# A change to a kernel

A Trainium2 kernel in raw Bass. Each change is traced through the code before it is run; then its result is given, and at the end why.

## The inputs

From the reference program:

~~~python
kernel_name = 'mk_macaron_d1_jaxref_r8_90a7e0'
_drawn_inputs = setup_inputs
def setup_inputs(seed: int=0):
    np.random.seed(seed)
    _w = jnp.asarray
    def _L0_attn_setup():
        import jax, jax.numpy as jnp
        import numpy as np
        N_HEAD = 16
        EPS = 1e-05
        ROPE_BASE = 10000.0
        key = jax.random.key(seed)
        ks = jax.random.split(key, 6)
        B, T, C = (2, 256, 128)
        s = 0.02
        return {'x': jax.random.normal(ks[0], (B, T, C), dtype=jnp.float32), 'wq': jax.random.normal(ks[1], (C, C), dtype=jnp.float32) * s, 'wk': jax.random.normal(ks[2], (C, C), dtype=jnp.float32) * s, 'wv': jax.random.normal(ks[3], (C, C), dtype=jnp.float32) * s, 'wproj': jax.random.normal(ks[4], (C, C), dtype=jnp.float32) * s, 'g_rms': jnp.ones((C // N_HEAD,), dtype=jnp.float32)}
    _L0_attn_in = _L0_attn_setup()
    def _L0_ffn_setup():
        import jax, jax.numpy as jnp
        import numpy as np
        D_MODEL, D_FF, N_EXP = (128, 512, 8)
        key = jax.random.key(seed)
        ks = jax.random.split(key, 8)
        s = lambda fan_in: 1.0 / np.sqrt(fan_in)
        x = jax.random.normal(ks[0], (4, 256, D_MODEL), dtype=jnp.float32)
        Wr = jax.random.uniform(ks[1], (N_EXP, D_MODEL), jnp.float32, -s(D_MODEL), s(D_MODEL))
        br = jax.random.uniform(ks[2], (N_EXP,), jnp.float32, -s(D_MODEL), s(D_MODEL))
        W1 = jax.random.uniform(ks[3], (N_EXP, D_FF, D_MODEL), jnp.float32, -s(D_MODEL), s(D_MODEL))
        b1 = jax.random.uniform(ks[4], (N_EXP, D_FF), jnp.float32, -s(D_MODEL), s(D_MODEL))
        W2 = jax.random.uniform(ks[5], (N_EXP, D_MODEL, D_FF), jnp.float32, -s(D_FF), s(D_FF))
        b2 = jax.random.uniform(ks[6], (N_EXP, D_MODEL), jnp.float32, -s(D_FF), s(D_FF))
        return {'x': x, 'Wr': Wr, 'br': br, 'W1': W1, 'b1': b1, 'W2': W2, 'b2': b2}
    _L0_ffn_in = _L0_ffn_setup()
    _d = {'L0_attn_x': _L0_attn_in['x'], 'L0_attn_wq': _L0_attn_in['wq'], 'L0_attn_wk': _L0_attn_in['wk'], 'L0_attn_wv': _L0_attn_in['wv'], 'L0_attn_wproj': _L0_attn_in['wproj'], 'L0_attn_g_rms': _L0_attn_in['g_rms'], 'L0_ffn_Wr': _L0_ffn_in['Wr'], 'L0_ffn_br': _L0_ffn_in['br'], 'L0_ffn_W1': _L0_ffn_in['W1'], 'L0_ffn_b1': _L0_ffn_in['b1'], 'L0_ffn_W2': _L0_ffn_in['W2'], 'L0_ffn_b2': _L0_ffn_in['b2']}
    _x0 = _d['L0_attn_x']
    _d['L0_attn_x'] = jax.random.normal(jax.random.fold_in(jax.random.key(seed), 1), (16, 256, 128), dtype=_x0.dtype)
    del _x0
    return _d
def setup_inputs(seed=0):
    import zlib
    import numpy as np
    out = dict(_drawn_inputs(seed))
    spreads = {'L0_attn_g_rms': (1.0, 0.6)}
    factors = {'L0_attn_wq': 6.196, 'L0_attn_wk': 8.0, 'L0_attn_wv': 5.443, 'L0_attn_wproj': 5.307}
    for name, (base, spread) in spreads.items():
        noise = np.random.default_rng([zlib.crc32(name.encode()), seed]).standard_normal(out[name].shape)
        drawn = base * np.exp(spread * noise) if base else spread * noise
        out[name] = jnp.asarray(drawn.astype(out[name].dtype))
    for name, factor in factors.items():
        out[name] = (out[name] * factor).astype(out[name].dtype)
    return out
~~~

## The kernel

This version passes the check below. Parts that the changes do not touch are left out, as marked.

~~~python
import concourse.bass as bass
from concourse import mybir
from contextlib import ExitStack
import numpy as np
P = 128
SEQ_TILES = 2
N_SEQ = 16
N_TILES = N_SEQ * SEQ_TILES
T = SEQ_TILES * P
N_HEAD = 16
HD = P // N_HEAD
N_EXP = 8
# ... lines 13 to 15 left out
S_TILES = N_TILES + N_EXP - 1
# ... lines 17 to 21 left out
R_XS = 15
FIRST_XS = 7
R_WS = 3
R_YS = 6
# ... lines 26 to 53 left out
               32: (12,), 33: (13,), 34: (14,), 35: (15,)}
N_LOT = 1 + N_CHUNK
ROW = P + 3
ROW_STEP = P + 16
CAP = N_TILES * P + P
R_X2 = 15
ROUTE_LOTS = ((0, 12), (12, 20), (20, 26), (26, 32))
LAST_LOT = len(ROUTE_LOTS) - 1
POOL_NORM_AT = {32: 0, 45: 1}
POOL_LOGITS_AT = {35: 0, 48: 1}
# ... lines 64 to 72 stand in the diff
STORE_AT.update({n: (2 * n - 98, 2 * n - 97) for n in range(55, 59)})
STORE_AT.update({n: (2 * n - 100, 2 * n - 99) for n in range(60, 63)})
TABLE_AT = 60
# ... lines 76 to 81 stand in the diff
LAST = {"norm": 3, "inverse": 5, "logits": 5, "hot": 6, "seen": 7, "rank": 9, "place": 8,
        "ends": 9, "gaps": 10, "experts": 11, "offsets": 12}
XN_AT = {-20: 0, -16: 1, -10: 2, -8: 3, -2: 4}
GATHER_STEP = [0, 1, 2, 3, 4, 5, 6, 9, 10, 13, 14, 17, 18, 21, 22, 25]
def program(nc, x, wqkvT, wpT, g_rms, wrT, br, w1T, b1, w2T, b2,
            ident, before, ones, expert_rank, tile_start, rope_cos, rope_sin, out):
    F32, F32R, I32, BF16 = mybir.dt.float32, mybir.dt.float32r, mybir.dt.int32, mybir.dt.bfloat16
    ALU, ACT, AX = mybir.AluOpType, mybir.ActivationFunctionType, mybir.AxisListType.X
    ds = bass.ds
    rows = nc.dram_tensor("rows", [N_TILES * P, ROW_STEP], F32).ap()
    slots = nc.dram_tensor("slots", [N_EXP * CAP + P, ROW], F32).ap()
# ... lines 93 to 98 left out
    with ctx:
# ... lines 100 to 103 left out
        def sem(name):
            return ctx.enter_context(nc.semaphore(name))
# ... lines 106 to 108 left out
        Sent = sb("Sent", [P, ROW])
# ... lines 110 to 121 left out
        I = sb("I", [P, P])
# ... lines 123 to 186 left out
        Xs2 = AtCol[:].rearrange("p b d i -> p (b d i)").bitcast(F32)[:, 0:R_X2 * ROW].rearrange("p (u r) -> p u r", r=ROW)
        Xr = sb("Xr", [P, 2, P])
        Pt = sb("Pt", [P, 2, GH, SEQ_TILES, T])
        Xs = Pt[:].rearrange("p u h c t -> p (u h c t)")[:, 0:R_XS * ROW].rearrange("p (u x) -> p u x", x=ROW)
# ... lines 191 to 196 left out
        Ys = sb("Ys", [P, R_YS, P])
# ... lines 198 to 206 left out
        Zero = sb("Zero", [P, HD])
# ... lines 208 to 218 left out
        PS = pb("PS", [P, 8, 512])
# ... lines 220 to 227 left out
        lgT_ps = sem("lgT_ps")
# ... lines 229 to 247 left out
        x2_in = [sem(f"x2_in{u}") for u in range(R_X2)]
# ... lines 249 to 258 left out
        totals_ready = sem("totals_ready")
        after_ready = sem("after_ready")
        counts_ps = sem("counts_ps")
        slots_ready = sem("slots_ready")
        at_col = sem("at_col")
        at_tile = sem("at_tile")
        ids_ready = sem("ids_ready")
        tok_ps = sem("tok_ps")
        tok_ready = sem("tok_ready")
        rows_out = sem("rows_out")
        b1_ps = sem("b1_ps")
        b1_ready = sem("b1_ready")
        b2_ps = sem("b2_ps")
        b2_ready = sem("b2_ready")
        xs_in = [sem(f"xs_in{u}") for u in range(R_XS)]
        ws_ready = sem("ws_ready")
        xsT_ps = sem("xsT_ps")
        xsT_ready = sem("xsT_ready")
        bs_ready = sem("bs_ready")
        xb_ready = sem("xb_ready")
        h_ps = sem("h_ps")
        hA_ready = sem("hA_ready")
        hB_ready = sem("hB_ready")
        y_ps = sem("y_ps")
        y_ready = sem("y_ready")
        copied = sem("copied")
        y_kept = [sem(f"y_kept{u}") for u in range(R_YS)]
        y_out = [sem(f"y_out{u}") for u in range(R_YS)]
        mid_in = [None] + [sem(f"mid_in{i}") for i in range(1, N_LOT + 1)]
        lot_stats = sem("lot_stats")
        lot_terms = sem("lot_terms")
        xn_seq = sem("xn_seq")
        filled6 = sem("filled6")
        emptied6 = sem("emptied6")
        filled7 = sem("filled7")
        emptied7 = sem("emptied7")
        qkT_ps = sem("qkT_ps")
        qkT_ready = sem("qkT_ready")
        ss_sum = sem("ss_sum")
        ss_ready = sem("ss_ready")
        ln_ready = sem("ln_ready")
        rr_ready = sem("rr_ready")
# ... lines 301 to 311 left out
        const_done = sem("const_done")
        block = ctx.enter_context(nc.Block())
        N_ALL = N_SEQ * N_GRP
        N_CONST = 20
# ... lines 316 to 323 left out
        for j in range(GROUPS[1], N_TILES):
            GATHER_AT.setdefault(GATHER_STEP[j - GROUPS[1]], []).append(j)
# ... lines 326 to 378 left out
        def norm_seq(n, ahead=0):
            b = [b for b in range(N_SEQ) if n == N_GRP * b - (11 if b < 3 else 10) - ahead]
            return b[0] if b else -1
        def rank_bank(i):
            return bank_of("rank", i)
        def xt_bank(n):
            return n % 2 if n < SINGLE else 0
        def y_bank(n):
            return 6 + n % 2 if n < SINGLE else 1
        def tile_expert(k, t):
            return (Exp2I if k and t >= FULL else ExpI)[0:1, t:t + 1]
        def h_bank(n):
            return 4 if tail(n) else 2 + 2 * (n % 2)
        def relus(n):
            return n - min(max(n - TAIL_TILE, 0), S_TILES - TAIL_TILE)
        def tail(n):
            return TAIL_TILE <= n < S_TILES
        def count(first, n, u):
            return len([t for t in range(first, n + 1) if t % R_YS == u])
        @block.sync
        def _(sp):
            for dst, src in ((I, ident), (Wr, wrT)):
                sp.dma_start(dst[:], src).then_inc(turn_in, 16)
            for c in range(N_CHUNK):
                a, b = c * CH, (c + 1) * CH
                sp.dma_start(X[:, a:b, :], x_tiles[:, a:b, :]).then_inc(x_in[c], 16)
            for dst, src in ((Before, before), (Br, br.partition_broadcast(P)),
                             (Rank, expert_rank), (Start, tile_start.rearrange("a t -> (a t)").partition_broadcast(P))):
                sp.dma_start(dst[:], src).then_inc(route_in, 16)
            sp.dma_start(B1rows[:], b1.rearrange("(r p) -> r p", p=P)).then_inc(b1_in, 16)
            sp.dma_start(B2row, b2.unsqueeze(0)).then_inc(b2_in, 16)
            half = N_EXP * D_FF // 2
            sp.dma_start(W1[:, 0:half], w1T[:, 0:half]).then_inc(w1_in, 16)
            sp.wait_ge(const_done, N_CONST)
            sp.wait_ge(ln_shift, 1)
            for c in range(N_CHUNK):
                a, b = c * CH, (c + 1) * CH
                sp.dma_start(row_tiles[:, a:b, :], XX[:, a:b, :]).then_inc(rows_out, 16)
            sp.dma_start(W1[:, half:], w1T[:, half:]).then_inc(w1_in, 16)
            for a in (0, half):
                sp.dma_start(W2[:, a:a + half], w2T[:, a:a + half]).then_inc(w2_in, 16)
            def maxima_rows(b):
                sp.wait_ge(*emptied("nmaxT", b))
                for g in range(N_GRP):
                    sp.dma_start(QkT[SPLIT:P:32, (N_GRP * b + g) % R_QK, 0, :].bitcast(F32),
                                 NmaxT[g:P:32, b % 2, :].bitcast(F32)).then_inc(max_in[(N_GRP * b + g) % R_QK], 16)
            def late_loads():
                for dst, src in ((G8, g_rms.partition_broadcast(P)), (Cos, rope_cos), (Sin, rope_sin)):
                    sp.dma_start(dst[:], src).then_inc(rope_in, 16)
                sp.dma_start(Wqkv[:, 0:2 * P], wqkvT[:, 0:2 * P]).then_inc(rope_in, 16)
                sp.dma_start(Wqkv[:, 2 * P + N_EXP:3 * P + N_EXP], wqkvT[:, 2 * P:3 * P]).then_inc(rope_in, 16)
                for g in range(N_GRP):
                    for h in range(GH):
                        at = 2 * GH * HD * (g // 2) + 2 * HD * h + HD * (g % 2)
                        sp.dma_start(Wp[at:at + HD, 0:P], wpT[HD * (GH * g + h):HD * (GH * g + h + 1), :]).then_inc(wp_in, 16)
                sp.dma_start(slots[N_EXP * CAP:N_EXP * CAP + P, :], Sent[:]).then_inc(sent_out, 16)
            for s in range(S_TILES):
                sp.wait_ge(y_ready, s + 1)
                into = mid_first if s < SINGLE else mid_second if s < SECOND else mid
                sp.dma_start(into[s * P:(s + 1) * P, :], Ys[:, s % R_YS, :]).then_inc(y_kept[s % R_YS], 16)
                if s in COPY_TILE:
                    tiles, whole, more = ((SINGLE, mid_first, mid_second), (SECOND, mid_second, mid))[COPY_TILE[s]]
                    for u in range(R_YS):
                        sp.wait_ge(y_kept[u], 16 * count(0, tiles - 1, u))
                    if COPY_TILE[s]:
                        sp.wait_ge(copied, 16)
                    sp.dma_start(more[0:tiles * P, :], whole).then_inc(copied, 16)
                if s == NMAX_TILE:
                    maxima_rows(0)
                if s == LATE_LOADS:
                    late_loads()
            for b in range(1, N_SEQ):
                maxima_rows(b)
            def fetch_tile(t):
                n = S_TILES + t
                if t >= R_X2:
                    sp.wait_ge(y_out[(n - R_X2) % R_YS], 16 * count(S_TILES, n - R_X2, (n - R_X2) % R_YS))
                first = sp.value_load(OffI[0:1, t:t + 1], min_val=0, max_val=N_EXP * CAP)
                sp.dma_start(Xs2[:, t % R_X2, :], slots[ds(first, P), :]).then_inc(x2_in[t % R_X2], 16)
            sp.wait_ge(offs_ready, 1)
            for i in range(LAST_LOT):
                sp.wait_ge(lot_out[i], 16 * (ROUTE_LOTS[i][1] - ROUTE_LOTS[i][0]))
            for t in range(FULL):
                fetch_tile(t)
            sp.wait_ge(sent_ready, 1)
            for e in range(N_EXP):
                first = sp.value_load(SentI[0:1, e:e + 1], min_val=0, max_val=N_EXP * CAP - P)
                sp.dma_start(slots[ds(first, P), :], Sent[:]).then_inc(sent_out, 16)
            sp.wait_ge(offs_ready, 2)
            sp.wait_ge(sent_out, 16 * (N_EXP + 1))
            sp.wait_ge(lot_out[LAST_LOT], 16 * (ROUTE_LOTS[LAST_LOT][1] - ROUTE_LOTS[LAST_LOT][0]))
            for t in range(FULL, S_TILES):
                fetch_tile(t)
            for u in range(R_YS):
                sp.wait_ge(y_out[u], 16 * count(S_TILES, 2 * S_TILES - 1, u))
        @block.gpsimd
        def _(pool):
            nc.gpsimd.iota(Col[:], [[1, P], [0, 2]], channel_multiplier=0, allow_small_or_imprecise_dtypes=True).then_inc(const_done, 1)
            nc.gpsimd.iota(Tile[:], [[1, S_TILES], [0, 2]], channel_multiplier=0, allow_small_or_imprecise_dtypes=True).then_inc(const_done, 1)
            nc.gpsimd.memset(XX[:, :, ROW:ROW_STEP], 0.0).then_inc(const_done, 1)
            nc.gpsimd.iota(FromEnd[:], [[P, N_TILES]], base=-N_TILES * P, channel_multiplier=0, allow_small_or_imprecise_dtypes=True).then_inc(const_done, 1)
            nc.gpsimd.iota(Row[:], [[0, 1]], channel_multiplier=1, allow_small_or_imprecise_dtypes=True).then_inc(const_done, 1)
            nc.gpsimd.memset(Smax[:], 0.0).then_inc(const_done, 1)
            nc.gpsimd.memset(HL[:, :, :, :, :, 3, :].rearrange("p u q t h d -> p (u q t h) d").bitcast(F32), 0.0).then_inc(const_done, 1)
            nc.gpsimd.memset(Vg[:], 0.0).then_inc(const_done, 1)
            nc.gpsimd.iota(Region[:], [[CAP, N_EXP]], channel_multiplier=0, allow_small_or_imprecise_dtypes=True).then_inc(const_done, 1)
            nc.gpsimd.iota(Id[:], [[P, N_TILES]], channel_multiplier=1).then_inc(const_done, 1)
            nc.gpsimd.memset(Sent[:], 0.0).then_inc(const_done, 1)
            pool.wait_ge(const_done, 11)
            nc.gpsimd.iota(Sent[:, P + 2:P + 3].bitcast(I32), [[0, 1]], base=N_TILES * P, channel_multiplier=0).then_inc(const_done, 1)
            nc.gpsimd.memset(Vg[:].rearrange("p u t k c -> p (u t k) c")[:, :, 0:GH * 32]
                             .rearrange("p n (h r) -> p n h r", r=32)[:, :, :, HD:HD + 1], 1.0).then_inc(const_done, 1)
            nc.gpsimd.memset(Zero[:], 0.0).then_inc(const_done, 1)
            nc.gpsimd.memset(HL[:, :, 1, :, :, 3, 0:1].rearrange("p u t h d -> p u (t h) d").bitcast(F32), 1.0).then_inc(const_done, 1)
            nc.gpsimd.memset(Ones[:], 1.0).then_inc(const_done, 1)
            nc.gpsimd.memset(Ranks32[:, 0, :], float(N_TILES)).then_inc(const_done, 1)
            nc.gpsimd.memset(Ranks32[:, 1, :], 0.0).then_inc(const_done, 1)
            nc.gpsimd.memset(Fresh[:], 1.0).then_inc(const_done, 1)
            pool.wait_ge(const_done, N_CONST - 1)
            nc.gpsimd.memset(Fresh[:, :, 0:1], 0.0).then_inc(const_done, 1)
            pool.wait_ge(const_done, N_CONST)
            pool.wait_ge(route_in, 16 * 4)
            pool.wait_ge(turn_in, 16 * 2)
            nc.gpsimd.tensor_scalar(NotBefore, Before[:], -1.0, 1.0, ALU.mult, ALU.add).then_inc(after_ready, 1)
            nc.gpsimd.tensor_copy(Ahead[:], Before[:]).then_inc(after_ready, 1)
            pool.wait_ge(after_ready, 1)
            nc.gpsimd.tensor_tensor(After, NotBefore, I[:], ALU.subtract).then_inc(after_ready, 1)
            def gather(t):
                u = t % R_XS
                if t >= R_XS:
                    pool.wait_ge(y_ready, t - R_XS + 1)
                pool.indirect_dma_start(
                    Xs[:, u, 0:P + 2], None, rows,
                    bass.IndirectOffsetOnAxis(ap=TokI[:, t:t + 1], axis=0),
                    bounds_check=N_TILES * P - 1, oob_is_err=False).then_inc(xs_in[u], 16)
            def stored(tiles):
                for u in range(R_YS):
                    pool.wait_ge(y_kept[u], 16 * count(0, tiles - 1, u))
            def place(i, j):
                if j == ROUTE_LOTS[i][0]:
                    pool.wait_ge(lot_ready, i + 1)
                pool.indirect_dma_start(
                    slots, bass.IndirectOffsetOnAxis(ap=SlotI[:, j:j + 1], axis=0),
                    XX[:, j, 0:ROW], None,
                    bounds_check=N_EXP * CAP - 1, oob_is_err=False).then_inc(lot_out[i], 16)
            def scatter(t):
                n = S_TILES + t
# ... lines 526 to 532 stand in the diff
                pool.indirect_dma_start(
                    X[:, j, :], None, whole,
                    bass.IndirectOffsetOnAxis(ap=SlotI[:, j:j + 1], axis=0),
                    bounds_check=tiles * P - 1, oob_is_err=False).then_inc(mid_in[lot(j)], 16)
            pool_norms = list(range(POOL_LOTS, N_LOT + 1)) + [N_LOT + 1 + i for i in (*POOL_NORM_AT.values(), LAST_LOT)]
            pool_logits = [*POOL_LOGITS_AT.values(), LAST_LOT]
            def lot_layernorm(i):
                r = LN[i]
                pt, ps = nc.gpsimd.tensor_tensor, nc.gpsimd.tensor_scalar
                done = 3 * pool_norms.index(i)
                if i <= N_LOT:
# ... lines 544 to 557 left out
            def rope(b, tt):
# ... lines 559 to 565 left out
                nc.gpsimd.tensor_tensor(Rot[:, u, :, tt, :].rearrange("p q (h d) -> p q h d", d=HD), heads,
                                        RopeA[:, tt].unsqueeze(2).to_broadcast([P, 2, N_HEAD, HD]), ALU.mult)
                half = HD // 2
                swapped = RotB[:, :, tt, :].rearrange("p q (h d) -> p q h d", d=HD)
                for a, c in ((0, half), (half, 0)):
                    last = nc.gpsimd.tensor_tensor(swapped[:, :, :, a:a + half], heads[:, :, :, c:c + half],
                                                   RopeB[:, tt, :, a:a + half].unsqueeze(2).to_broadcast([P, 2, N_HEAD, half]),
                                                   ALU.mult)
                last.then_inc(rot_terms, 1)
                if tt == 1:
                    j = SEQ_TILES * b
                    pool.wait_ge(std_ready, lot(j))
                    nc.gpsimd.tensor_tensor(Lg[:, j:j + SEQ_TILES, :], QkRaw[:, u, :, 2 * P:2 * P + N_EXP],
                                            Std[:, j:j + SEQ_TILES].unsqueeze(2).to_broadcast([P, SEQ_TILES, N_EXP]),
# ... lines 580 to 582 left out
            def split(b):
# ... lines 584 to 589 left out
                if b >= len(HIGH_TILE):
                    for qk, slots in HIGH:
                        hl = HL[:, u, qk].rearrange("p t h s d -> p (t h) s d")
                        last = nc.gpsimd.tensor_tensor(hl[:, :, slots, :],
                                                       Rn[:, u, n * qk:n * qk + n].unsqueeze(2).to_broadcast([P, n, 2, HD]),
                                                       Zero[:].unsqueeze(1).unsqueeze(1).to_broadcast([P, n, 2, HD]), ALU.add)
# ... lines 596 to 602 left out
            def lot_logits(i):
                r = slice(*ROUTE_LOTS[i])
                shape = [P, r.stop - r.start, N_EXP]
                pool.wait_ge(ln_rstd, N_LOT + 2 + i)
                nc.gpsimd.tensor_tensor(NegMr[:, r], Mean[:, r], Rstd[:, r], ALU.mult).then_inc(lg_terms, 1)
                pool.wait_ge(*emptied("proj", r.stop // SEQ_TILES - 1))
                nc.gpsimd.tensor_tensor(Lg[:, r], Lg[:, r], Rstd[:, r].unsqueeze(2).to_broadcast(shape), ALU.mult).then_inc(lg_terms, 1)
                pool.wait_ge(lg_terms, 2 * pool_logits.index(i) + 2)
                nc.gpsimd.tensor_scalar(NegMr[:, r], NegMr[:, r], -1.0, None, ALU.mult).then_inc(ln_shift, 1)
                nc.gpsimd.tensor_tensor(Lg[:, r], Lg[:, r], Br[:].unsqueeze(1).to_broadcast(shape), ALU.add).then_inc(lg_ready, 1)
            def step(n):
                if n in DRAIN_AT:
                    nc.gpsimd.drain()
                for k, j in enumerate(STORE_AT.get(n, ())):
                    pool.wait_ge(exp_ready, 2 * n + k)
# ... lines 618 to 623 stand in the diff
                    split(norm_seq(n))
                if seq(n, 14) >= 0:
                    rope(seq(n, 14), 1)
                for j in GATHER_AT.get(n, ()):
# ... lines 628 to 637 stand in the diff
            for t in range(FIRST_XS):
                gather(t)
            ahead = list(range(FIRST_XS, S_TILES))
            for t in range(S_TILES):
                pool.wait_ge(y_ready, t + 1)
                for _ in range(GATHERS.get(t, 1)):
                    if ahead:
                        gather(ahead.pop(0))
                for j in EARLY_LOADS.get(t, ()):
                    if j == 0:
                        stored(SINGLE)
                        pool.wait_ge(tables_ready, 1)
                    if j == GROUPS[0]:
                        stored(SECOND)
                        pool.wait_ge(copied, 16)
                    fetch(j)
                for n in RAMP_POOL.get(t, ()):
                    step(n)
            stored(S_TILES)
            pool.wait_ge(copied, 16 * 2)
            for n in range(RAMP_END, END):
# ... lines 659 to 673 stand in the diff
                pe.wait_ge(x_in[c], 16)
                if c >= len(TURN_BANKS):
                    pe.wait_ge(xnT_ready, c - len(TURN_BANKS) + 1)
                for u in range(CH):
                    last = nc.tensor.transpose(PS[:, TURN_BANKS[c % len(TURN_BANKS)], u * P:(u + 1) * P], X[:, CH * c + u, :], I[:])
                last.then_inc(xnT_ps, 1)
            def logits(r):
                pe.wait_ge(xnT_ready, CH * (r + 1))
                for i in range(CH):
                    last = nc.tensor.matmul(PS[32 * i:32 * i + 32, LGT_BANKS[r], :], Wr32[:], XT[:, CH * r + i, :],
                                            start=True, stop=True)
                last.then_inc(lgT_ps, 1)
# ... lines 686 to 720 left out
            def experts(k):
# ... lines 722 to 743 left out
                def down(t):
# ... lines 745 to 750 left out
                    if n >= SINGLE:
                        pe.wait_ge(y_ready, n)
                    elif n >= 2:
                        pe.wait_ge(y_ready, n - 1)
                    for c in range(FC):
                        last = nc.tensor.matmul(PS[:, y_bank(n), 0:P], HsT[:, n % 2, c, :],
# ... lines 757 to 760 left out
                for t in range(S_TILES + 1):
                    if k:
                        for n in DRAIN_FIRST.get(t, ()):
                            step(n)
                        if t == LAST["rank"]:
# ... lines 766 to 772 left out
                    if k:
                        for n in DRAIN_SECOND.get(t, ()):
# ... lines 775 to 779 left out
                    if not k:
# ... lines 781 to 784 left out
                        for n in RAMP_PE.get(t, ()):
                            step(n)
            def fill_const(count):
                for _ in range(count):
                    nc.tensor.matmul(PS[:, 7, :], Col[:, :, 0], Col[:].rearrange("p c i -> p (c i)").unsqueeze(1).to_broadcast([P, 2, 2 * P]),
# ... lines 790 to 889 left out
            def wp_turn():
                pe.wait_ge(wp_in, 16 * N_HEAD)
                pe.wait_ge(y_ready, SINGLE)
# ... lines 893 to 911 left out
            def step(n):
# ... lines 913 to 916 left out
                if n == 0:
                    pe.wait_ge(y_ready, S_TILES)
# ... lines 919 to 936 left out
            pe.wait_ge(const_done, 1)
# ... lines 938 to 969 left out
        def _(act):
            def copy(dst, src):
                return nc.scalar.activation(dst, src, ACT.Copy)
# ... lines 973 to 980 left out
            def chunk_copy(c):
                act.wait_ge(xnT_ps, c + 1)
                copy(XT[:, c, :], PS[:, TURN_BANKS[c % len(TURN_BANKS)], :]).then_inc(xnT_ready, 1)
            def logits_copy(r):
                act.wait_ge(lgT_ps, r + 1)
                copy(LgT[:, r, :], PS[:, LGT_BANKS[r], :]).then_inc(lgT_ready, 1)
            def ids():
                act.wait_ge(at_tile, 1)
                act.wait_ge(const_done, N_CONST)
                nc.scalar.activation(Ids[:, :, 1, :, :], AtTile[:], ACT.Copy, scale=Row[:, 0:1]).then_inc(ids_ready, 1)
            def experts(k):
                K0 = k * S_TILES
                def x_evacuate(t):
# ... lines 994 to 997 left out
                    copy(XsT[:, n % 2, :], PS[:, xt_bank(n), 0:P]).then_inc(xsT_ready, 1)
# ... lines 999 to 1008 left out
                def w_copy(t):
# ... lines 1010 to 1013 left out
                    copy(Ws[:, n % R_WS, :], W1[:, ds(e * D_FF, D_FF)]).then_inc(ws_ready, 1)
# ... lines 1015 to 1019 left out
                def run():
                    x_evacuate(0)
                    for t in range(S_TILES):
                        if k:
                            for n in DRAIN_FIRST.get(t, ()):
                                step(n)
                            if t == LAST["inverse"]:
# ... lines 1027 to 1034 left out
                        if k:
                            for n in DRAIN_SECOND.get(t, ()):
                                step(n)
                        else:
                            if t == WP_TURN:
                                act.wait_ge(wpT_ps, 1)
                                copy(WpT[:], PS[:, 7, 0:P]).then_inc(wpT_ready, 1)
                            if t in INVERSE_TILE:
                                inverse_deviation(INVERSE_TILE[t])
                            for n in RAMP_ACT.get(t, ()):
# ... lines 1045 to 1048 left out
            def exps(m, pair):
                if pair == 0:
                    act.wait_ge(score_ps, m + 1)
                    if m == 0:
                        act.wait_ge(y_ready, S_TILES)
# ... lines 1054 to 1056 left out
            def yu_copy(j):
# ... lines 1058 to 1061 left out
                copy(YuT[:, j % N_GRP, :], PS[:, 6, 0:T]).then_inc(emptied6, 1)
# ... lines 1063 to 1067 left out
            def turn_copy(n):
                b, c = seq(n, -7), seq(n, 17)
                act.wait_ge(*filled("turn", n))
                if b >= 0:
                    last = copy(YnT[:], PS[:, 7, 0:T])
                if c >= 0:
                    if c >= 2:
                        act.wait_ge(*filled("qkv1", c - 2))
                    last = copy(XnT[:, c % 2, 0:T], PS[:, 7, T:2 * T])
# ... lines 1077 to 1083 left out
            def qkv_copy(b, tt):
# ... lines 1085 to 1088 left out
                copy(QkRaw[:, b % 2, tt, :], PS[:, bank_of(f"qkv{tt}", b), 0:2 * P + N_EXP])
                copy(Vg[:, b % R_V, tt, :, 0:GH * 32].rearrange("p k (h r) -> p k h r", r=32)[:, :, :, 0:HD],
                     PS[:, bank_of(f"qkv{tt}", b), 2 * P + N_EXP:3 * P + N_EXP].rearrange("p (k h d) -> p k h d", k=N_GRP, d=HD)).then_inc(emptied(f"qkv{tt}", b)[0], 1)
            def qkT_copy(m):
# ... lines 1093 to 1095 left out
                copy(QkT[:, m % R_QK].rearrange("p q t -> p (q t)"), PS[:, qkT_bank(m), :]).then_inc(qkT_copied(m)[0], 1)
# ... lines 1097 to 1119 left out
            def high(b):
                u, n = b % 2, SEQ_TILES * N_HEAD
                act.wait_ge(rn_ready, b + 1)
                for qk, slots in HIGH:
                    hl = HL[:, u, qk].rearrange("p t h s d -> p (t h) s d")
                    last = copy(hl[:, :, slots, :], Rn[:, u, n * qk:n * qk + n].unsqueeze(2).to_broadcast([P, n, 2, HD]))
                last.then_inc(hi_ready, 1)
            def step(n):
# ... lines 1128 to 1147 left out
                if norm_seq(n, 1) >= 0:
                    inverse_root(norm_seq(n, 1))
# ... lines 1150 to 1156 left out
            for c in range(6):
                chunk_copy(c)
            logits_copy(0)
            for c in range(6, N_CHUNK):
                chunk_copy(c)
            logits_copy(1)
            inverse_deviation(0)
            act.wait_ge(b1_ps, 1)
            copy(B1T[:], PS[:, 4, 0:N_EXP * FC]).then_inc(b1_ready, 1)
            for i, bank in enumerate(B2_BANKS):
# ... lines 1167 to 1172 stand in the diff
            run()
            begin, run = experts(1)
            for n in range(RAMP_END, TAIL):
                step(n)
                if n == TAIL - 3:
                    begin()
            run()
        @block.vector
        def _(dve):
            def link(ins):
# ... lines 1183 to 1215 left out
            def scaled_logits(r, logits):
                shape = [P, r.stop - r.start, N_EXP]
                link(tt_(Lg[:, r], logits, Rstd[:, r].unsqueeze(2).to_broadcast(shape), ALU.mult))
                link(tt_(Lg[:, r], Lg[:, r], Br[:].unsqueeze(1).to_broadcast(shape), ALU.add))
            def one_hot(r):
                shape = [P, r.stop - r.start, N_EXP]
                over_experts = lambda a: a.unsqueeze(2).to_broadcast(shape)
                ranks = Rank[:].unsqueeze(1).to_broadcast(shape)
# ... lines 1224 to 1226 left out
            def pick(r):
                shape = [P, r.stop - r.start, N_EXP]
                over_experts = lambda a: a.unsqueeze(2).to_broadcast(shape)
                ranks = Rank[:].unsqueeze(1).to_broadcast(shape)
# ... lines 1231 to 1236 left out
            def slot_numbers(r, groups=()):
                shape = [P, r.stop - r.start, N_EXP]
                if groups:
                    a, b, c = groups
                    for k, (lo, hi) in enumerate(((0, a), (a, b), (b, c))):
                        last = tt_(Place[:, lo:hi], Seen[:, lo:hi], Bases[:, k].unsqueeze(1).to_broadcast([P, hi - lo, N_EXP]), ALU.add)
                    link(last)
                    past, far = [P, c - a, N_EXP], [P, c - b, N_EXP]
                    tt_(Lg[:, a:c], Place[:, a:c], Ends[:, 0].unsqueeze(1).to_broadcast(past), ALU.is_ge)
                    link(tt_(Far, Place[:, b:c], Limit[:].unsqueeze(1).to_broadcast(far), ALU.is_ge))
                    tt_(Lg[:, a:c], Lg[:, a:c], Jump[:, 0].unsqueeze(1).to_broadcast(past), ALU.mult)
                    link(tt_(Far, Far, Jump[:, 1].unsqueeze(1).to_broadcast(far), ALU.mult))
                    link(tt_(Place[:, a:c], Place[:, a:c], Lg[:, a:c], ALU.add))
                    link(tt_(Place[:, b:c], Place[:, b:c], Far, ALU.add))
                else:
                    link(tt_(Place[:, r], Seen[:, r], Base[:].unsqueeze(1).to_broadcast(shape), ALU.add))
# ... lines 1253 to 1262 left out
            def tile_experts(a, b, into):
                shape = [P, b - a, N_EXP]
                link(tt_(ExpC[:, a:b], End[:].unsqueeze(1).to_broadcast(shape),
                         Start[:, 0:b - a].unsqueeze(2).to_broadcast(shape), ALU.is_le))
                link(nc.vector.tensor_reduce(ExpF[:, a:b], ExpC[:, a:b], AX, ALU.add))
                return ts_(into[:, a:b], ExpF[:, a:b], float(N_EXP - 1), None, ALU.min)
            def tile_offsets(a, b):
                shape = [P, b - a, N_EXP]
                link(tt_(ExpC[:, a:b], ExpC[:, a:b], Gap[:].unsqueeze(1).to_broadcast(shape), ALU.mult))
                link(nc.vector.tensor_reduce(OffF[:, a:b], ExpC[:, a:b], AX, ALU.add))
                link(tt_(OffF[:, a:b], OffF[:, a:b], Start[:, 0:b - a], ALU.add))
            def lot_logits(i):
                r = slice(*ROUTE_LOTS[i])
                row_shift(i + 1)
                dve.wait_ge(*emptied("proj", r.stop // SEQ_TILES - 1))
                scaled_logits(r, Lg[:, r])
# ... lines 1279 to 1324 left out
            def route():
                every = slice(0, N_TILES)
                for r in range(2):
                    half = slice(r * N_TILES // 2, (r + 1) * N_TILES // 2)
                    dve.wait_ge(logits_ps, r + 1)
                    last = tt_(Lg[:, half].rearrange("p (i u) e -> p u i e", u=CH),
                               PS[:, LG_BANKS[r], :].rearrange("p (u i x) -> p u i x", u=CH, i=CH)[:, :, :, 0:N_EXP],
                               Rstd[:, half].rearrange("p (i u) -> p u i", u=CH).unsqueeze(3).to_broadcast([P, CH, CH, N_EXP]),
# ... lines 1333 to 1335 left out
                link(tt_(Lg[:], Lg[:], Br[:].unsqueeze(1).to_broadcast([P, N_TILES, N_EXP]), ALU.add))
                one_hot(every)
                pick(every)
                dve.wait_ge(const_done, N_CONST)
# ... lines 1340 to 1354 left out
                tt_(Bases[:], PS[:, 3, 3 * N_EXP:6 * N_EXP].rearrange("p (k e) -> p k e", e=N_EXP),
                    Base[:].unsqueeze(1).to_broadcast([P, 3, N_EXP]), ALU.add)
# ... lines 1357 to 1361 left out
                dve.wait_ge(const_done, N_CONST)
                link(nc.vector.tensor_copy(DivF[:], Div[:]))
                def pairs(v):
                    return v.rearrange("p (b i) -> p b i", i=2).unsqueeze(2)
                wide = [P, N_PAIR, S_TILES, 2]
                tt_(AtTile[:], Tile[:].unsqueeze(1).to_broadcast(wide), pairs(DivF[:]).to_broadcast(wide), ALU.is_equal).then_inc(at_tile, 1)
                dve.wait_ge(at_tile, 1)
                tt_(Ids[:, :, 0, :, :], AtTile[:], pairs(FromEnd[:]).to_broadcast(wide), ALU.mult).then_inc(ids_ready, 1)
                half = [P, COL_TILES // 2, P, 2]
                for b in (slice(c, c + COL_TILES // 2) for c in range(0, N_PAIR, COL_TILES // 2)):
                    tt_(AtCol[:, b], Col[:].unsqueeze(1).to_broadcast(half),
                        pairs(ModF[:])[:, b].to_broadcast(half), ALU.is_equal).then_inc(at_col, 1)
# ... lines 1374 to 1377 left out
                dve.wait_ge(ids_ready, 2)
                link(tt_(ExpC2, Ends[:].rearrange("p k e -> p (k e)").unsqueeze(1).to_broadcast(wide),
                         Start[:].unsqueeze(2).to_broadcast(wide), ALU.is_le))
                link(nc.vector.tensor_reduce(ExpF[:], ExpC2, AX, ALU.add))
                link(nc.vector.tensor_copy(ExpI[:], ExpF[:]))
                ts_(ExpI[:], ExpI[:], N_EXP - 1, None, ALU.bitwise_and).then_inc(slots_ready, 1)
                dve.wait_ge(slots_ready, 1)
                dve.wait_ge(b1_ready, 1)
                dve.wait_ge(b2_ready, 1)
            def experts(k):
                K0 = k * S_TILES
                def scale(t):
                    n = K0 + t
                    u, ring, sems, xs = (t % R_X2, R_X2, x2_in, Xs2) if k else (t % R_XS, R_XS, xs_in, Xs)
                    dve.wait_ge(sems[u], 16 * (t // ring + 1))
                    if n >= 2:
                        dve.wait_ge(xsT_ps, n - 1)
                    ts_(Xr[:, n % 2, :], xs[:, u, 0:P], xs[:, u, P:P + 1], xs[:, u, P + 1:P + 2],
                        ALU.mult, ALU.add).then_inc(xr_ready, 1)
                def load(t):
                    n = K0 + t
                    e = dve.value_load(tile_expert(k, t), min_val=0, max_val=N_EXP - 1)
                    if n >= 2:
                        dve.wait_ge(hA_ready, n - 1)
                        dve.wait_ge(hB_ready, relus(n - 1))
                    nc.vector.tensor_copy(Bs[:, n % 2, :], B1T[:, ds(e * FC, FC)]).then_inc(bs_ready, 1)
                    xs = Xs2[:, t % R_X2, 0:P] if k else Xs[:, t % R_XS, 0:P]
                    tt_(xs, xs, B2[:, ds(e * P, P)], ALU.add).then_inc(xb_ready, 1)
                def relu(t):
                    n = K0 + t
                    dve.wait_ge(h_ps, n + 1)
                    dve.wait_ge(bs_ready, n + 1)
                    if n >= 2:
                        dve.wait_ge(y_ps, n - 1)
                    for c in range(2, FC):
                        last = ts_(HsT[:, n % 2, c, :], PS[:, h_bank(n) + 1, (c - 2) * P:(c - 1) * P],
                                   Bs[:, n % 2, c:c + 1], 0.0, ALU.add, ALU.max)
                    last.then_inc(hB_ready, 1)
                def output(t):
# ... lines 1417 to 1429 stand in the diff
                load(0)
                for t in range(S_TILES + 1):
                    if not k and tail(t):
                        maxima(t - TAIL_TILE, 0)
                    elif t < S_TILES:
                        relu(t)
                    if t + 2 < S_TILES:
                        scale(t + 2)
                    if t + 1 < S_TILES:
                        if k and t + 1 == FULL:
                            dve.wait_ge(slots_ready, 3)
# ... lines 1441 to 1443 left out
                    if k:
                        for n in DRAIN_FIRST.get(t, ()) + DRAIN_SECOND.get(t, ()):
                            step(n)
                        last_lot(t)
                    else:
# ... lines 1449 to 1456 left out
                        for n in RAMP_DVE.get(t, ()):
# ... lines 1458 to 1463 left out
            def rope_tables():
                half = HD // 2
                dve.wait_ge(rope_in, 16 * 5)
                for qk in range(2):
                    scale = HD ** -0.5 if qk == 0 else 1.0
                    for a, c in ((0, half), (half, 0)):
                        wide = [P, SEQ_TILES, half]
                        g_same = G8[:, a:a + half].unsqueeze(1).to_broadcast(wide)
                        g_swap = G8[:, c:c + half].unsqueeze(1).to_broadcast(wide)
# ... lines 1473 to 1495 left out
            def normalise(b):
                u = b % 2
                dve.wait_ge(rr_ready, b + 1)
                dve.wait_ge(rot_ready, SEQ_TILES * (b + 1))
                if b >= 2:
                    dve.wait_ge(hl_ready, b - 1)
                n = SEQ_TILES * 2 * N_HEAD
                tt_(Rn[:, u], Rot[:, u].rearrange("p q t (h d) -> p (q t h) d", d=HD),
                    Rr[:, u].unsqueeze(2).to_broadcast([P, n, HD]), ALU.mult).then_inc(rn_ready, 1)
# ... lines 1505 to 1520 left out
            def y_normalise(b):
# ... lines 1522 to 1527 left out
                tt_(Yn[:].rearrange("p t (n j d) -> p (t n) j d", j=2, d=HD), yb[:, :, :, 0:HD],
                    Rden[:].unsqueeze(3).to_broadcast([P, SEQ_TILES * N_HEAD // 2, 2, HD]), ALU.mult)\
                    .then_inc(emptied7, 1)
            def residual(b):
                dve.wait_ge(*filled("proj", b))
                xs = X[:, SEQ_TILES * b:SEQ_TILES * (b + 1), :]
# ... lines 1534 to 1536 left out
                tt_(xs, ps[:, :, 0:P], xs, ALU.add)
# ... lines 1538 to 1548 left out
            def step(n):
# ... lines 1550 to 1558 left out
                    maxima(n + MAX_LEAD, 1)
                if n < 0:
                    if n in XN_AT:
                        xn(XN_AT[n])
                elif seq(n, 20) >= 0:
                    xn(seq(n, 20))
                if late(n):
                    small_take(n)
                if n in STATS_AT:
                    reload(STATS_AT[n])
                    if STATS_AT[n] < POOL_LOTS:
# ... lines 1570 to 1577 stand in the diff
                    layernorm(N_LOT + 1 + NORM_AT[n])
                if n in LOGITS_AT:
                    lot_logits(LOGITS_AT[n])
                if n in HOT_AT:
                    if HOT_AT[n] < len(POOL_LOGITS_AT):
                        dve.wait_ge(lg_ready, HOT_AT[n] + 1)
                    one_hot(slice(*ROUTE_LOTS[HOT_AT[n]]))
                if n in PICK_AT:
# ... lines 1586 to 1591 stand in the diff
                i = len(ROUTE_LOTS) - 1
                r = slice(*ROUTE_LOTS[i])
                if t == LAST["hot"]:
                    dve.wait_ge(lg_ready, len(POOL_LOGITS_AT) + 1)
                    one_hot(r)
                if t == LAST["seen"]:
                    pick(r)
                    lot_seen(i)
                if t == LAST["place"]:
                    lot_take(i)
                    lot_place(i)
                if t == LAST["ends"]:
                    rest_ends()
                if t == LAST["gaps"]:
                    rest_gaps()
                if t == LAST["experts"]:
                    rest_experts()
                if t == LAST["offsets"]:
# ... lines 1610 to 1667 left out
~~~

## The check

Each version is built for the chip and then run in the instruction-level simulator with its race detector on. The run must end, and the outputs must be finite and agree with the reference within bounds. A version can fail by a data race, a semaphore race, a deadlock, NaN or inf, wrong values, a read of memory that it has not written, or a refusal by the build. The simulator fills memory that was never written with NaN and refuses most reads of bytes that still belong to an earlier tile.

## Change 1, to the kernel above

~~~diff
--- before.py
+++ after.py
@@ -64,9 +64,9 @@
 NORM_AT = {56: 2}
 INVERSE_AT = {34: 0, 47: 1, 57: 2}
 LOGITS_AT = {57: 2}
-HOT_AT = {38: 0, 50: 1, 57: 2}
+HOT_AT = {37: 0, 49: 1, 57: 2}
 PICK_AT = {38: 0, 50: 1, 57: 2}
-SEEN_AT = {39: 0, 51: 1, 57: 2}
+SEEN_AT = {38: 0, 50: 1, 57: 2}
 RANK_AT = {41: 0, 53: 1, 59: 2}
 PLACE_AT = {42: 0, 54: 1, 59: 2}
 STORE_AT = {n: (n - 43,) for n in range(43, 55)}
@@ -76,6 +76,8 @@
 FULL = ROUTE_LOTS[LAST_LOT - 1][1] - N_EXP + 1
 TAIL = 65
 DRAIN_AT = (43, 55)
+LAST_STORES = {9: 1, 10: 1, 11: 1, 12: 1, 13: 1, 14: 1}
+CATCH_UP = (17, 20, 23, 26, 29, 32)
 LATE_LOADS = 3
 DRAIN_FIRST = {1: (65,)}
 DRAIN_SECOND = {2: (66, 67), 3: (68,)}
@@ -526,7 +528,7 @@
                 pool.wait_ge(y_ready, n + 1)
                 pool.indirect_dma_start(
                     out, bass.IndirectOffsetOnAxis(ap=Xs2[:, t % R_X2, P + 2:P + 3].bitcast(I32), axis=0),
-                    Ys[:, n % R_YS, :], None,
+                    Xs2[:, t % R_X2, 0:P], None,
                     bounds_check=N_TILES * P - 1, oob_is_err=False).then_inc(y_out[n % R_YS], 16)
             def fetch(j):
                 whole, tiles = (mid_first, SINGLE) if j < GROUPS[0] else (mid_second, SECOND) if j < GROUPS[1] else (mid, S_TILES)
@@ -618,6 +620,8 @@
                     place([i for i, (a, b) in enumerate(ROUTE_LOTS) if a <= j < b][0], j)
                 if STATS_AT.get(n - 1, 0) >= POOL_LOTS:
                     lot_layernorm(STATS_AT[n - 1])
+                if n in POOL_LOGITS_AT:
+                    lot_logits(POOL_LOGITS_AT[n])
                 if seq(n, 16) >= 0:
                     rope(seq(n, 16), 0)
                 if norm_seq(n) > 0:
@@ -628,10 +632,6 @@
                     fetch(j)
                 if n in POOL_NORM_AT:
                     lot_layernorm(N_LOT + 1 + POOL_NORM_AT[n])
-                if n in POOL_LOGITS_AT:
-                    lot_logits(POOL_LOGITS_AT[n])
-            pool.wait_ge(lgT_ps, 2)
-            nc.gpsimd.memset(Xs, 0.0).then_inc(const_done, 1)
             pool.wait_ge(const_done, N_CONST + 1)
             pool.wait_ge(rows_out, 16 * N_CHUNK)
             pool.wait_ge(tok_ready, 1)
@@ -659,15 +659,18 @@
                 step(n)
             nc.gpsimd.drain()
             last = list(range(*ROUTE_LOTS[LAST_LOT]))
+            owed = []
             for t in range(S_TILES):
-                for _ in range(2):
-                    if t > LAST["place"] and last:
-                        place(LAST_LOT, last.pop(0))
                 if t == LAST["norm"]:
                     lot_layernorm(N_LOT + 1 + LAST_LOT)
                 if t == LAST["logits"]:
                     lot_logits(LAST_LOT)
-                scatter(t)
+                owed.append(t)
+                pool.wait_ge(y_ready, S_TILES + t + 1)
+                for _ in range(LAST_STORES.get(t, 0)):
+                    place(LAST_LOT, last.pop(0))
+                for _ in range(0 if t in LAST_STORES else 2 if t in CATCH_UP else 1):
+                    scatter(owed.pop(0))
         @block.tensor
         def _(pe):
             def turn_chunk(c):
@@ -1167,6 +1170,8 @@
                 act.wait_ge(b2_ps, i + 1)
                 last = nc.scalar.activation(B2[:, i * D_FF:(i + 1) * D_FF], PS[:, bank, :], ACT.Copy, scale=0.5)
             last.then_inc(b2_ready, 1)
+            act.wait_ge(const_done, N_CONST)
+            copy(Xs, Zero[:, 0:1].unsqueeze(1).to_broadcast([P, R_XS, ROW])).then_inc(const_done, 1)
             ids()
             begin, run = experts(0)
             begin()
@@ -1417,13 +1422,10 @@
                     n = K0 + t
                     dve.wait_ge(y_ps, n + 1)
                     dve.wait_ge(xb_ready, n + 1)
-                    if n >= R_YS:
-                        if n - R_YS < S_TILES:
-                            dve.wait_ge(y_kept[n % R_YS], 16 * count(0, n - R_YS, n % R_YS))
-                        else:
-                            dve.wait_ge(y_out[n % R_YS], 16 * count(S_TILES, n - R_YS, n % R_YS))
+                    if not k and n >= R_YS:
+                        dve.wait_ge(y_kept[n % R_YS], 16 * count(0, n - R_YS, n % R_YS))
                     xs = Xs2[:, t % R_X2, 0:P] if k else Xs[:, t % R_XS, 0:P]
-                    nc.vector.scalar_tensor_tensor(out=Ys[:, n % R_YS, :], in0=PS[:, y_bank(n), 0:P], scalar=0.5, in1=xs,
+                    nc.vector.scalar_tensor_tensor(out=xs if k else Ys[:, n % R_YS, :], in0=PS[:, y_bank(n), 0:P], scalar=0.5, in1=xs,
                                                    op0=ALU.mult, op1=ALU.add).then_inc(y_ready, 1)
                 scale(0)
                 scale(1)
@@ -1570,8 +1572,6 @@
                         layernorm(STATS_AT[n])
                 if seq(n, 13) >= 0:
                     sums(seq(n, 13))
-                if norm_seq(n) >= 0:
-                    normalise(norm_seq(n))
                 if n in PLACE_AT:
                     lot_place(PLACE_AT[n])
                 if n in NORM_AT:
@@ -1586,6 +1586,8 @@
                     pick(slice(*ROUTE_LOTS[PICK_AT[n]]))
                 if n in SEEN_AT:
                     lot_seen(SEEN_AT[n])
+                if norm_seq(n) >= 0:
+                    normalise(norm_seq(n))
                 if n == TABLE_AT:
                     full_table()
             def last_lot(t):
~~~

### Trace

1. The diff, hunk by hunk.
   - Tables: `HOT_AT` moves to 37/49 and `SEEN_AT` to 38/50. `LAST_STORES` and `CATCH_UP` are new.
   - `scatter`: the source changes from `Ys[:, n % R_YS, :]` to `Xs2[:, t % R_X2, 0:P]`. Its semaphore stays `y_out[n % R_YS]`.
   - Pool `step`: `lot_logits` moves before the ropes and split. The Pool memset of `Xs` and its `lgT_ps` wait are removed.
   - Pool tail loop: the stores of the last lot (`place`) and the scatters are re-timed through `owed`.
   - ACT: a broadcast copy of `Zero` into `Xs` performs the 21st `const_done` increment.
   - DVE `output`: the second pass writes in place into `Xs2`, and the `y_out` wait is gone.
   - DVE `step`: `normalise` moves after hot, pick and seen.

2. Hot, pick, seen and normalise. `norm_seq(n)` gives n = 4b-10 for b >= 3, taking `N_GRP` as 4 (16 heads in groups with `P` split by 32; its line is left out). Normalise then falls at 38 and 50 beside pick and seen, and not at 57. Could hot at 37 run before its logits? It waits `lg_ready >= 1`, which Pool raises in step 35. Hot at 49 waits for `lg_ready >= 2`, raised by Pool in step 48. Both Pool steps come before the Pool split that needs `rn_ready` of steps 38 and 50. No cycle appears in the printed lines. The body of `lot_seen` is left out, so nothing rests on it.

3. Pool logits earlier in a step. `lot_logits(0)` waits `ln_rstd >= N_LOT+2` and `emptied("proj", 5)`. `lot_logits(1)` waits for proj 9. The statistics come from Pool steps 32 and 45, and ACT inverts at 34 and 47. Neither needs any Pool rope in step 35 or 48 by any printed line.

4. The zeroing of `Xs`. `Xs` is a view of `Pt`; the old wait `lgT_ps >= 2` went before the memset. Is that order lost? ACT runs `logits_copy(1)` earlier, whose first line is `act.wait_ge(lgT_ps, r + 1)` with r = 1, so the same count is met before the new copy.
   The source `Zero[:, 0:1].unsqueeze(1).to_broadcast([P, R_XS, ROW])` is [128,15,131], the shape of `Xs`. `Zero` is written by Pool's memset under `const_done`, and ACT waits for `N_CONST`. SBUF in and out is legal for ACT.

5. The count of `const_done`. Twenty increments come from Pool, and ACT adds its own only after seeing 20, so no waiter for 20 can be satisfied by it too early. Pool waits 21 before `gather`. Could this deadlock? ACT first needs `b1_ps` and `b2_ps`. Pool goes on to wait for `tok_ready`, which depends on ACT's `ids()` anyway, and `ids()` follows the same ACT waits. The edge adds no new kind of dependency.

6. The last loop on Pool, `S_TILES` = 32+8-1 = 39. At t = 0..8 one scatter goes out each time, tiles 0..8. At t = 9..14 there are six `place` calls and no scatter; the lot is (26,32), so `last` holds exactly six. At t = 15 tile 9 goes, at 16 tile 10, at 17 tiles 11 and 12, at 18 tile 13, at 19 tile 14, at 20 tiles 15 and 16. From 15 to 38 there are 24 trips plus 6 catch-ups, 30 scatters, equal to 39-9. `owed` ends empty and never underflows.

7. Does the delay deadlock the fetches? `FULL` = 26-8+1 = 19. Fetch 19 needs all of `lot_out[3]`, complete after Pool's t = 14, which needs only `y_ready` of tile 14. DVE first needs tile 19 in `scale(19)` at its t = 17. Fetch 24 needs scatter 9, issued at Pool t = 15, and DVE wants tile 24 at t = 22. Fetch 29 needs scatter 14, issued at t = 19, and is wanted at t = 27. No cycle. Pool's logits at t = 5 come after `y_ready` of tile 4, while DVE's hot waits at t = 6, which also closes.

8. The in-place output. `out=xs` with `in1=xs` is the same AP in fp32, element over itself, with the other input from PSUM. That instruction is `scalar_tensor_tensor`, which has two tensor inputs and so no 2-port split of one source. `load` wrote `xs` before, and `output` waits `xb_ready >= n+1`. Scatter waits `y_ready >= n+1`, and columns 0:P and P+2 are disjoint. The bytes of a slot are refilled by `fetch_tile(t)` behind a `y_out` wait. Whether that wait really names the right scatter is the next question.

9. `y_out` by hand. `y_out[u]` has six semaphores, u = n % 6, while the buffer now has 15 slots. Tile t = 0 is n = 39, u = 3. Tile t = 6 is n = 45, u = 3. Tile t = 12 is n = 51, u = 3. Each scatter adds 16.
   `fetch_tile(15)` has n = 54 and waits `y_out[39 % 6]`, that is `y_out[3]`, for 16*count(39, 39, 3) = 16.
   Before the change, DVE's output of n = 45 waited `y_out[3] >= 16`, so scatter 45 could not be issued before scatter 39 had landed. That wait is the line removed.

10. Does something else keep scatter 39 and scatter 45 apart? Pool issues 45 after `y_ready >= 46`. DVE's output of 45 now waits only `y_ps` and `xb_ready`. Its data come from fetch 6, which has t < 15 and no `y_out` wait. Pool's one `drain()` is before the loop. SP waits for scatter 39 only at fetch 15, and tile 15 is not needed until DVE's t = 13. So no edge runs from completion of scatter 39 to issue of scatter 45, and both can be in flight on `y_out[3]`.

11. Does the Pool queue order completions? The Trainium skill's page on DMA says the 16 engines finish independently, each adding its own +1, and that with two DMAs sharing one semaphore in flight an intermediate sum can fill the count before the first has landed. It also says that two DMAs through the same engine are not ordered and nothing orders them across engines. Fifteen +1s of 39 and one of 45 meet `>= 16`, and fetch 15 would then overwrite `Xs2` slot 0 while scatter 39 may still read it.
    A middle trip repeats it: fetch 21 waits `y_out[3] >= 32` for tiles 39 and 45, while 51, issued by the re-timed loop at Pool t = 17, need not be ordered behind 45. The last wait takes the full total and is unambiguous.

12. Other semaphores. `y_kept` keeps its guard in the first pass through `if not k and n >= R_YS`. `x2_in` and `xs_in` have one semaphore per slot. `lot_out` and `sent_out` are waited at full totals.

13. Weighing. The tables, zeroing, scatter counts and in-place arithmetic close. The fault left is the ring mismatch: six `y_out` semaphores for up to fifteen scatters in flight, once DVE's wait is dropped. It shows as a wait that increments of different scatters can meet. The overwritten slot is its consequence, a data race met afterwards. The remaining doubt is whether the detector treats scatters of one Pool queue as completing in order. The forecast is a semaphore race at `fetch_tile(15)`.

Verdict before the run: it fails with a semaphore race (chance of passing: 30 in 100).

### Result

The version failed with a semaphore race.

~~~text
SemaphoreRace: Pool (I-1952) increments semaphore 212:y_out3 from 16 to 32 and is not ordered after SP (I-493)'s wait for it >= 16, which can be met by Pool (I-1903) (incremented it to 16) and also by this update: on hardware the wait may pass after either.
~~~

## Trying a fix

Steps 9 to 11 found this fault: SP's wait for 16 on `y_out3` is the one in `fetch_tile(15)`; Pool's two increments are scatters 0 and 6, tiles 39 and 45. A repair needs one count per `Xs2` slot; the fifteen `xs_in` semaphores are idle by then.

~~~diff
--- before.py
+++ after.py
@@ -286,5 +286,5 @@
         copied = sem("copied")
         y_kept = [sem(f"y_kept{u}") for u in range(R_YS)]
-        y_out = [sem(f"y_out{u}") for u in range(R_YS)]
+        slot_gathers = [len(range(u, S_TILES, R_XS)) for u in range(R_XS)]
         mid_in = [None] + [sem(f"mid_in{i}") for i in range(1, N_LOT + 1)]
         lot_stats = sem("lot_stats")
@@ -453,7 +453,6 @@
                 maxima_rows(b)
             def fetch_tile(t):
-                n = S_TILES + t
                 if t >= R_X2:
-                    sp.wait_ge(y_out[(n - R_X2) % R_YS], 16 * count(S_TILES, n - R_X2, (n - R_X2) % R_YS))
+                    sp.wait_ge(xs_in[t % R_X2], 16 * (slot_gathers[t % R_X2] + t // R_X2))
                 first = sp.value_load(OffI[0:1, t:t + 1], min_val=0, max_val=N_EXP * CAP)
                 sp.dma_start(Xs2[:, t % R_X2, :], slots[ds(first, P), :]).then_inc(x2_in[t % R_X2], 16)
@@ -472,6 +471,6 @@
             for t in range(FULL, S_TILES):
                 fetch_tile(t)
-            for u in range(R_YS):
-                sp.wait_ge(y_out[u], 16 * count(S_TILES, 2 * S_TILES - 1, u))
+            for u in range(R_X2):
+                sp.wait_ge(xs_in[u], 16 * (slot_gathers[u] + len(range(u, S_TILES, R_X2))))
         @block.gpsimd
         def _(pool):
@@ -530,5 +529,5 @@
                     out, bass.IndirectOffsetOnAxis(ap=Xs2[:, t % R_X2, P + 2:P + 3].bitcast(I32), axis=0),
                     Xs2[:, t % R_X2, 0:P], None,
-                    bounds_check=N_TILES * P - 1, oob_is_err=False).then_inc(y_out[n % R_YS], 16)
+                    bounds_check=N_TILES * P - 1, oob_is_err=False).then_inc(xs_in[t % R_X2], 16)
             def fetch(j):
                 whole, tiles = (mid_first, SINGLE) if j < GROUPS[0] else (mid_second, SECOND) if j < GROUPS[1] else (mid, S_TILES)
~~~

Slot 0 has three gathers, 48, so `fetch_tile(15)` waits for 64, which only scatter 0 completes. Scatter 15 follows that fetch through `x2_in` and `y_ready`. All first-pass `xs_in` waits precede any scatter. Each later trip closes alike, the final totals are exact, and no semaphore is added. What remains is a left-out use of `y_out`, a wrong gather count, or a second fault in the retimed steps hidden behind this message. Chance of passing: 80 in 100.

The patched version passed the check.

The run confirms that a count for each `Xs2` slot removes the race and that the reused `xs_in` semaphores bring no new fault the check can see; the patched version was not run on a chip. The patch cures the fault. It adds no semaphore, keeps the in-place output and the re-timed stores, and gives up no part of change 1. The other hunks passed together with it, none tested alone. "A repair needs one count per `Xs2` slot" is too strict: six semaphores would also do if each later scatter on one were again issued only after the earlier one had completed, as before change 1.

## Why change 1 failed

Before change 1, DVE's `output` waited for the scatter six tiles back, so its `y_ready` kept Pool from issuing the next scatter on the same semaphore. That ordered the later increment after the one that SP's wait counted. The wait went with the staging through `Ys`. The patch instead orders the later increment on a slot's semaphore after SP's wait, through the fetch, `x2_in` and `y_ready`.

The deciding rule is in the message, and the Trainium skill's DMA page agrees: each of 16 engines posts its own +1, and two DMAs in flight on one semaphore can meet a wait before the first has finished. On a chip, fetch 15 could then overwrite `Xs2` slot 0 while scatter 0 (n = 39) still reads it (not run).

The trace in hindsight. Steps 9 to 11 decided it. The recount agrees for 54-15 = 39, counts 16 and 32, `FULL` = 19, and 9+24+6 = 39 scatters.

One slip: step 10, "Pool's one `drain()` is before the loop". The code also drains in `step` for `DRAIN_AT = (43, 55)`, so three run; all precede the loop and the conclusion stands.

The result settles step 13's doubt: scatters of one Pool queue are not taken as completing in order. Step 2 assumed `N_GRP` is 4, and step 5 leaned on left-out lines for `tok_ready`. The overwrite of slot 0 that step 11 named was not reported; the patched version removes it too.

To carry over. When a change drops a staging buffer and the wait that guarded its reuse, check whether that wait also kept successive DMAs on one semaphore apart. If the number of semaphores is smaller than the ring they now guard, recount each partial wait by hand. Such a wait is safe where every increment that it does not count is ordered after the wait, or after the increments that it counts.
